# Token-mixing attention narrowed to the 64 keys of each query's own half: score, softmax, transpose, value-mix and constant layouts

A Trainium2 kernel in raw Bass, reviewed for correctness before it was run.

## The reference

~~~python
import numpy as np
import jax
import jax.numpy as jnp
def _softmax(x, axis=-1):
    return jax.nn.softmax(x, axis=axis)
def _gelu(x):
    return jax.nn.gelu(x, approximate=True)
def _silu(x):
    return jax.nn.silu(x)
def _sigmoid(x):
    return jax.nn.sigmoid(x)
def _layernorm(x, axis=-1, eps=1e-05):
    m = jnp.mean(x, axis=axis, keepdims=True)
    v = jnp.var(x, axis=axis, keepdims=True)
    return (x - m) / jnp.sqrt(v + eps)
def _scatter_add(tgt, idx, src, axis=0):
    return tgt.at[idx].add(src)
def _segment_sum(src, seg, n):
    return jax.ops.segment_sum(src, seg, n)
kernel_name = 'mk_audio_tower_d1_tok_audfeat768_r4_c40f69'
def setup_inputs(seed: int=0):
    np.random.seed(seed)
    _w = jnp.asarray
    def _rec_inputs():
        import jax
        import jax.numpy as jnp
        _rk = jax.random.key(seed)
        x = -0.000147625 + 0.999875 * jax.random.normal(jax.random.fold_in(_rk, 1), (64, 256, 192), jnp.float32)
        return x
    x = _rec_inputs()
    def _L0_tok_setup():
        import jax, jax.numpy as jnp
        import numpy as np
        T = 16
        N = 196
        B = 16
        D = 192
        key = jax.random.key(seed)
        k1, k2, k3, k4, k5 = jax.random.split(key, 5)
        return {'x': jax.random.normal(k1, (N, B * T, D), dtype=jnp.float32), 'Wq': jax.random.normal(k2, (T // 2, T), dtype=jnp.float32) * 0.25, 'bq': jax.random.normal(k3, (T // 2,), dtype=jnp.float32) * 0.02, 'Wkv': jax.random.normal(k4, (T, T), dtype=jnp.float32) * 0.25, 'bkv': jax.random.normal(k5, (T // 2,), dtype=jnp.float32) * 0.02}
    _L0_tok_all = _L0_tok_setup()
    _L0_tok_in = {k: v for k, v in _L0_tok_all.items() if k in ('Wq', 'bq', 'Wkv', 'bkv')}
    del _L0_tok_all
    def _L0_attn_setup():
        import jax, jax.numpy as jnp
        import numpy as np
        N_HEAD = 12
        N_KV_HEADS = 3
        KV_REPEAT = 4
        HEAD_DIM = 64
        BLOCK = 256
        SCALE = (HEAD_DIM * 4 / 12) ** (-0.5)
        ROPE_BASE = 10000.0
        def rope_cos_sin(T, d):
            inv_freq = 1.0 / ROPE_BASE ** (jnp.arange(0, d, 2, dtype=jnp.float32) / d)
            t = jnp.arange(T, dtype=jnp.float32)
            freqs = jnp.outer(t, inv_freq)
            return (jnp.cos(freqs), jnp.sin(freqs))
        def apply_rope(x, cos, sin):
            d = x.shape[-1] // 2
            x1, x2 = (x[..., :d], x[..., d:])
            c = cos[None, None]
            s = sin[None, None]
            return jnp.concatenate([x1 * c + x2 * s, -x1 * s + x2 * c], axis=-1)
        key = jax.random.key(seed)
        ks = jax.random.split(key, 5)
        B, T, E = (1, 768, 192)
        x = jax.random.normal(ks[0], (B, T, E), dtype=jnp.float32)
        w = 1.0 / np.sqrt(E)
        Wq = jax.random.normal(ks[1], (E, N_HEAD * HEAD_DIM), dtype=jnp.float32) * w
        Wk = jax.random.normal(ks[2], (E, N_KV_HEADS * HEAD_DIM), dtype=jnp.float32) * w
        Wv = jax.random.normal(ks[3], (E, N_KV_HEADS * HEAD_DIM), dtype=jnp.float32) * w
        Wo = jax.random.normal(ks[4], (N_HEAD * HEAD_DIM, E), dtype=jnp.float32) * w
        return {'x': x, 'Wq': Wq, 'Wk': Wk, 'Wv': Wv, 'Wo': Wo}
    _L0_attn_all = _L0_attn_setup()
    _L0_attn_in = {k: v for k, v in _L0_attn_all.items() if k in ('Wq', 'Wk', 'Wv', 'Wo')}
    del _L0_attn_all
    def _L0_ffn_setup():
        import jax, jax.numpy as jnp
        import numpy as np
        B, S, D_IN, D_HID, D_OUT = (32, 128, 192, 768, 192)
        key = jax.random.key(seed)
        k1, k2, k3, k4 = jax.random.split(key, 4)
        init_k = float(np.sqrt(1.0 / D_IN))
        init_k2 = float(np.sqrt(1.0 / D_HID))
        x = jax.random.normal(k1, (B, S, D_IN), dtype=jnp.float32)
        in_weight = jax.random.uniform(k2, (D_HID, D_IN), dtype=jnp.float32, minval=-init_k, maxval=init_k)
        in_bias = jax.random.uniform(k3, (D_HID,), dtype=jnp.float32, minval=-init_k, maxval=init_k)
        out_weight = jax.random.uniform(k4, (D_HID, D_OUT), dtype=jnp.float32, minval=-init_k2, maxval=init_k2)
        return {'x': x, 'in_weight': in_weight, 'in_bias': in_bias, 'out_weight': out_weight}
    _L0_ffn_all = _L0_ffn_setup()
    _L0_ffn_in = {k: v for k, v in _L0_ffn_all.items() if k in ('in_weight', 'in_bias', 'out_weight')}
    del _L0_ffn_all
    return {'x': x, 'L0_tok_Wq': _L0_tok_in['Wq'], 'L0_tok_bq': _L0_tok_in['bq'], 'L0_tok_Wkv': _L0_tok_in['Wkv'], 'L0_tok_bkv': _L0_tok_in['bkv'], 'L0_attn_Wq': _L0_attn_in['Wq'], 'L0_attn_Wk': _L0_attn_in['Wk'], 'L0_attn_Wv': _L0_attn_in['Wv'], 'L0_attn_Wo': _L0_attn_in['Wo'], 'L0_ffn_in_weight': _L0_ffn_in['in_weight'], 'L0_ffn_in_bias': _L0_ffn_in['in_bias'], 'L0_ffn_out_weight': _L0_ffn_in['out_weight']}
def reference(x, L0_tok_Wq, L0_tok_bq, L0_tok_Wkv, L0_tok_bkv, L0_attn_Wq, L0_attn_Wk, L0_attn_Wv, L0_attn_Wo, L0_ffn_in_weight, L0_ffn_in_bias, L0_ffn_out_weight):
    import jax
    import jax.numpy as jnp
    def _L0_tok_ref(x, Wq, bq, Wkv, bkv):
        import jax, jax.numpy as jnp
        import numpy as np
        T = 16
        N = 196
        B = 16
        D = 192
        n, bt, d = x.shape
        t = Wkv.shape[0]
        b = bt // t
        t2 = t // 2
        scale = 1.0 / np.sqrt(d).astype(np.float32)
        xv = x.reshape(n, b, t, d).transpose(1, 0, 3, 2)
        q = jnp.einsum('bndt,st->bnds', xv, Wq) + bq
        kv_bias = jnp.concatenate([jnp.zeros_like(bkv), bkv])
        kv = jnp.einsum('bndt,st->bnds', xv, Wkv) + kv_bias
        kv = kv.reshape(b, n, d, 2, t2)
        k = kv[:, :, :, 0, :]
        v = kv[:, :, :, 1, :]
        q = q * scale
        attn = jax.nn.softmax(jnp.einsum('bnds,bndr->bnsr', q, k), axis=-1)
        out = q.transpose(0, 1, 3, 2) + jnp.einsum('bnsr,bndr->bnsd', attn, v)
        return out.transpose(1, 0, 2, 3).reshape(n, b * t2, d)
    def _L0_attn_ref(x, Wq, Wk, Wv, Wo):
        import jax, jax.numpy as jnp
        import numpy as np
        N_HEAD = 12
        N_KV_HEADS = 3
        KV_REPEAT = 4
        HEAD_DIM = 64
        BLOCK = 256
        SCALE = (HEAD_DIM * 4 / 12) ** (-0.5)
        ROPE_BASE = 10000.0
        def rope_cos_sin(T, d):
            inv_freq = 1.0 / ROPE_BASE ** (jnp.arange(0, d, 2, dtype=jnp.float32) / d)
            t = jnp.arange(T, dtype=jnp.float32)
            freqs = jnp.outer(t, inv_freq)
            return (jnp.cos(freqs), jnp.sin(freqs))
        def apply_rope(x, cos, sin):
            d = x.shape[-1] // 2
            x1, x2 = (x[..., :d], x[..., d:])
            c = cos[None, None]
            s = sin[None, None]
            return jnp.concatenate([x1 * c + x2 * s, -x1 * s + x2 * c], axis=-1)
        B, T, E = x.shape
        q = (x @ Wq).reshape(B, T, N_HEAD, HEAD_DIM).transpose(0, 2, 1, 3)
        k = (x @ Wk).reshape(B, T, N_KV_HEADS, HEAD_DIM).transpose(0, 2, 1, 3)
        v = (x @ Wv).reshape(B, T, N_KV_HEADS, HEAD_DIM).transpose(0, 2, 1, 3)
        k = jnp.repeat(k, KV_REPEAT, axis=1)
        v = jnp.repeat(v, KV_REPEAT, axis=1)
        cos, sin = rope_cos_sin(T, HEAD_DIM)
        q = apply_rope(q, cos, sin)
        k = apply_rope(k, cos, sin)
        scores = jnp.einsum('bhqd,bhkd->bhqk', q, k) * jnp.float32(SCALE)
        i = jnp.arange(T)
        start = jnp.clip(i - BLOCK // 2, 0, T - BLOCK)
        j = jnp.arange(T)
        valid = (j[None, :] >= start[:, None]) & (j[None, :] < start[:, None] + BLOCK)
        scores = jnp.where(valid[None, None], scores, jnp.float32(-1e+30))
        attn = jax.nn.softmax(scores, axis=-1)
        out = jnp.einsum('bhqk,bhkd->bhqd', attn, v)
        out = out.transpose(0, 2, 1, 3).reshape(B, T, N_HEAD * HEAD_DIM)
        return out @ Wo
    def _L0_ffn_ref(x, in_weight, in_bias, out_weight):
        import jax, jax.numpy as jnp
        import numpy as np
        B, S, D_IN, D_HID, D_OUT = (32, 128, 192, 768, 192)
        lead = x.shape[:-1]
        xt = x.reshape(-1, in_weight.shape[1])
        h = jax.nn.gelu(jnp.einsum('td,hd->th', xt, in_weight) + in_bias, approximate=False)
        out = jnp.einsum('th,ho->to', h, out_weight)
        return out.reshape(*lead, out_weight.shape[1])
    h = _L0_tok_ref(x, L0_tok_Wq, L0_tok_bq, L0_tok_Wkv, L0_tok_bkv)
    h = h + _L0_attn_ref(_layernorm(h, axis=-1), L0_attn_Wq, L0_attn_Wk, L0_attn_Wv, L0_attn_Wo)
    h = h + _L0_ffn_ref(_layernorm(h, axis=-1), L0_ffn_in_weight, L0_ffn_in_bias, L0_ffn_out_weight)
    return h
_drawn_inputs = setup_inputs
def setup_inputs(seed=0):
    import zlib
    import numpy as np
    out = dict(_drawn_inputs(seed))
    spreads = {}
    factors = {'L0_tok_bq': 3.845, 'L0_ffn_in_bias': 3.291}
    for name, (base, spread) in spreads.items():
        noise = np.random.default_rng([zlib.crc32(name.encode()), seed]).standard_normal(out[name].shape)
        drawn = base * np.exp(spread * noise) if base else spread * noise
        out[name] = jnp.asarray(drawn.astype(out[name].dtype))
    for name, factor in factors.items():
        out[name] = (out[name] * factor).astype(out[name].dtype)
    return out
~~~

## The kernel before

This version passed the check below.

Parts that the change does not touch are left out, as marked.

~~~python
from contextlib import ExitStack
import numpy as np
import concourse.bass as bass
from concourse import mybir
ALU = mybir.AluOpType
ACT = mybir.ActivationFunctionType
F32 = mybir.dt.float32
F32R = mybir.dt.float32r
BF16 = mybir.dt.bfloat16
AX_X = mybir.AxisListType.X
P = 128
D = 192
D2 = D - P
DP = 2 * P
T = 16
T2 = T // 2
NH, NKV, HD = 12, 3, 64
REP = NH // NKV
DQ, DKV = NH * HD, NKV * HD
NW = DQ + 2 * P + DKV
V_COLS = slice(NW - DP, NW)
V_OF = DP - DKV
PROJ = (3, 0, 1, 2)
HID = 768
NM = HID // P
SCALE = float(np.float32((HD * 4 / 12) ** -0.5))
TOK_SCALE = float(np.float32(1.0) / np.sqrt(np.float32(D)))
EPS = 1e-5
HEADS = (0, 4, 1, 5, 2, 6, 3, 7, 8, 10, 9, 11)
SLOT = {h: h if h < 8 else (8, 9, 10, 11)[h - 8] for h in range(NH)}
SCORE_ORDER = (8, 4, 9, 5, 0, 6, 1, 7, 2, 10, 3, 11)
BANK_ENDS = (7, 3, 11)
GROUPS = (1, 0, 2)
B32 = 32
NB = P // B32
PIECES = ((0, 8), (8, 4))
NEG = -1e30
HEAD_ROWS = [16 * r + i + 32 * u for r in range(2) for u in range(2) for i in range(16)]
GELU_ORDER = (4, 5, 0, 1, 2, 3)
FFN_BANKS = {True: (0, 2, 1), False: (0, 1, 2)}
SWAP = [(i + 16) % 32 for i in range(32)]
def const_tables():
    inv = (1.0 / np.power(np.float32(10000.0), np.arange(0, HD, 2, dtype=np.float32) / np.float32(HD))).astype(np.float32)
    fr = np.outer(np.arange(P, dtype=np.float32), inv).astype(np.float32)
    cos, sin = np.cos(fr).astype(np.float32), np.sin(fr).astype(np.float32)
    row = np.arange(P)
    blk = (row[:, None] // T2 == row[None, :] // T2)
    def lanes(low, high, factor):
        rows = (np.concatenate([low, high], 1) * np.float32(factor)).astype(np.float32).T[HEAD_ROWS]
        return np.concatenate([rows, rows], 0)
    return {
        "ident": np.eye(P, dtype=np.float32),
        "rope_kc": lanes(cos, cos, 1.0), "rope_ks": lanes(sin, -sin, 1.0),
        "rope_qc": lanes(cos, cos, SCALE), "rope_qs": lanes(sin, -sin, SCALE),
        "score_mask": np.where(blk, 0.0, NEG).astype(np.float32),
        "block_ones": (row[:, None] // T == np.arange(P // 2)[None, :] // T2).astype(np.float32),
        "key_ones": (row[:, None] % (P // 2) // T2 == row[None, :] // T).astype(np.float32),
    }
def program(nc, x, w_tok, b_tok, bq_row, bv_row, w_att1, w_att2, wo, w_in1, w_in2, b_in, w_out,
            c_ident, c_rope_kc, c_rope_ks, c_rope_qc, c_rope_qs, c_mask, c_blk, c_keys, out):
    NSEQ = x.shape[0]
    NP = NSEQ // 2
    with ExitStack() as ctx:
        def sb(name, shape, dt=F32):
            return ctx.enter_context(nc.sbuf_tensor(name, shape, dt))
        def sem(name):
            return ctx.enter_context(nc.semaphore(name))
        RING = [ctx.enter_context(nc.psum_tensor(f"ring{a}", [P, 1536], F32)) for a in range(2)]
        B6 = ctx.enter_context(nc.psum_tensor("bank6", [P, 512], F32))
        B7 = ctx.enter_context(nc.psum_tensor("bank7", [P, 512], F32))
        TOK_QK, TOK_REST = RING[1][:, 0:512], RING[1][:, 512:512 + DP]
        TOK_S, TOK_M, TOK_H = RING[1][:, 512 + DP:1024], B7[:, 0:DP], RING[0][:, 512:512 + 2 * D]
        HIDDEN = (RING[0][:, 1024:1536], B6[:], RING[1][:, 512:1024])
        ATT_Y, ATT_Y0, ATT_YB = RING[1][:, 1024:1024 + D], B6[:, 0:D], B7[:, 0:D]
        RING_0 = (RING[0][:, 0:512], RING[0][:, 512:DQ])
        HEADS_0 = (B7[:], RING[1][:, 1024:1024 + DP])
        LAST_T, LAST_Y = (B7[:], RING[1][:, 0:512], B7[:]), B7[:, 0:D]
        FFN_Y, FFN_Y_END = B6[:, 0:2 * D], (RING[0][:, 0:D], RING[0][:, 512:512 + D])
        FIRST_T = (B6[:], B7[:], RING[0][:, 1024:1536])
        V_MM = RING[0][:, 1024:1536].rearrange("p (a c) -> p a c", a=2)
        ident = sb("ident", [P, P])
        rope_kc, rope_ks, rope_qc, rope_qs = (sb(n, [P, P]) for n in ("rope_kc", "rope_ks", "rope_qc", "rope_qs"))
        smask, blk = sb("smask", [P, P]), sb("blk", [P, P // 2])
        half_neg, warm = sb("half_neg", [P, 2]), sb("warm", [P, 2])
        still = sb("still", [P, 2 * D])
        wrep, blk_keys = sb("wrep", [P, 2 * T2 + T]), sb("blk_keys", [P, P])
        bd_qk, bd_v = sb("bd_qk", [P, P]), sb("bd_v", [P, P])
        bqk_row, bias_rows = sb("bqk_row", [P, DP]), sb("bias_rows", [P, 1])
        bias_sc, bias_qv, t_bias = sb("bias_sc", [P, 1]), sb("bias_qv", [P, P]), sb("t_bias", [P, 2])
        w_raw1, w_raw2 = sb("w_raw1", [P, NW]), sb("w_raw2", [P, NW])
        WH1, WL1, W2S = (sb(n, [P, NW], F32R) for n in ("WH1", "WL1", "W2S"))
        wo_sb = sb("wo_sb", [P, NM, D])
        win_raw = sb("win_raw", [P, 2 * HID])
        FH1, FL1, F2S = (sb(n, [P, HID], F32R) for n in ("FH1", "FL1", "F2S"))
        b_hid, wout_sb = sb("b_hid", [P, NM]), sb("wout_sb", [P, NM, D])
        x_sb = sb("x_sb", [P, 2, 2, D])
        x2_sb = sb("x2_sb", [P, 2, 2 * D2])
        qkT1, qT2, kT2 = sb("qkT1", [P, 2, DP]), sb("qT2", [P, 2, P]), sb("kT2", [P, P])
        t_s, t_e, t_a, t_aT = (sb(n, [P, 2, P]) for n in ("t_s", "t_e", "t_a", "t_aT"))
        t_m = sb("t_m", [P, 2, 2, P // 2])
        t_c, t_d = sb("t_c", [P, 2, P]), sb("t_d", [P, 2, P])
        t_neg, t_sum, t_rs = (sb(n, [P, 2]) for n in ("t_neg", "t_sum", "t_rs"))
        h_next = sb("h_next", [P, 2, D])
        h_cur, h_wait = [sb("h_cur0", [P, D]), sb("h_cur1", [P, D])], sb("h_wait", [P, D])
        st1, mv1, ve1, rs1 = sb("st1", [P, 2, 6]), sb("mv1", [P, 2, 2]), sb("ve1", [P, 2]), sb("rs1", [P, 2])
        xn = sb("xn", [P, 2, DP])
        XH, XL = sb("XH", [P, 2, 2, P], F32R), sb("XL", [P, 2, 2, P], F32R)
        rot_c, rot_s, qkT = (sb(n, [P, 4, 2, 2, P]) for n in ("rot_c", "rot_s", "qkT"))
        m_neg, e_sum, e_rcp = (sb(n, [P, 2, NH]) for n in ("m_neg", "e_sum", "e_rcp"))
        E, EB, ET = (sb(n, [P, 2, NH * P]) for n in ("E", "EB", "ET"))
        v_tok, v_late, OT = sb("v_tok", [P, 2, DKV]), sb("v_late", [P, DKV]), sb("OT", [P, 2, DQ])
        h2, h2_kept = sb("h2", [P, 2, D]), sb("h2_kept", [P, 2, D])
        st2, mv2, ve2, rs2 = sb("st2", [P, 2, 6]), sb("mv2", [P, 2, 2]), sb("ve2", [P, 2]), sb("rs2", [P, 2])
        hn, off2 = sb("hn", [P, 2, DP]), sb("off2", [P, 1])
        HH, HL = sb("HH", [P, 2, 2, P], F32R), sb("HL", [P, 2, 2, P], F32R)
        G, out_sb = sb("G", [P, NM, 2 * P]), sb("out_sb", [P, 2, D])
        s_w0, s_res, s_last, s_last_act = sem("s_w0"), sem("s_res"), sem("s_last"), sem("s_last_act")
        s_keys = sem("s_keys")
        s_const, s_w1, s_w2, s_w3 = sem("s_const"), sem("s_w1"), sem("s_w2"), sem("s_w3")
        s_scaled, s_bd, s_hi, s_lo, s_zero, s_warm = (
            sem(n) for n in ("s_scaled", "s_bd", "s_hi", "s_lo", "s_zero", "s_warm"))
        s_warm_exp, s_padded, s_still, s_low = sem("s_warm_exp"), sem("s_padded"), sem("s_still"), sem("s_low")
        pool_passed, dve_passed = sem("pool_passed"), sem("dve_passed")
        x_loaded = sem("x_loaded")
        qkT_mm, s_mm, m_mm, h_mm = (sem(n) for n in ("qkT_mm", "s_mm", "m_mm", "h_mm"))
        tqk_out, s_masked, s_max = (sem(n) for n in ("tqk_out", "s_masked", "s_max"))
        t_exp, t_rcp, t_norm = sem("t_exp"), sem("t_rcp"), sem("t_norm")
        aT_out, m_out, h_out = sem("aT_out"), sem("m_out"), sem("h_out")
        bias_out, bias_sum = sem("bias_out"), sem("bias_sum")
        ln1_st, ln1_mv, ln1_ve, ln1_rs, xn_out = (
# ... lines 131 to 153 left out
        spill = nc.dram_tensor("spill", (2, P, NH * P), F32, kind="Internal").ap()
# ... lines 155 to 172 left out
        def _(sp):
# ... lines 174 to 178 left out
            def blocks_moved(a, q):
                for k, g in enumerate(GROUPS):
# ... lines 181 to 186 left out
                    sp.dma_start(spill[a, :, c].rearrange("p (j e) -> p j e", j=NB)[:, :, own],
                                 EB[:, a, c].rearrange("p (j e) -> p j e", j=NB)[:, :, own]).then_inc(spilled[k], 16)
                for k, (s0, heads) in enumerate(PIECES):
                    c = slice(s0 * P, (s0 + heads) * P)
# ... lines 191 to 224 left out
            load(0)
            sp.dma_start(blk_keys[:], c_keys).then_inc(s_keys, 16)
            for dst, src in ((smask, c_mask), (ident, c_ident), (rope_kc, c_rope_kc), (rope_ks, c_rope_ks),
                             (rope_qc, c_rope_qc), (rope_qs, c_rope_qs)):
# ... lines 229 to 242 left out
        def _(act):
# ... lines 244 to 255 left out
            def step(p, att, tok, ffn, fin):
# ... lines 257 to 267 left out
                def heads_out(q, banks):
                    for b, c in enumerate((slice(0, 512), slice(512, DQ))):
                        heads = (c.stop - c.start) // P
                        act.wait_ge(pv_mm, 4 * q + b + 1)
                        nc.scalar.copy(OT[:, 0, c].rearrange("p (h i c) -> p h i c", h=heads, i=NB),
                                       banks[b].rearrange("p (i h c) -> p h i c", h=heads, i=NB)).then_inc(OT_out, 1)
                def v_out_of_psum():
                    need(act, pv_mm, 4 * (p - 1) + 2)
                    act.wait_ge(v_mm, p + 1)
                    nc.scalar.copy(v_tok[:], V_MM[:, :, V_OF:DP]).then_inc(v_out, 1)
                def h_added():
                    act.wait_ge(h_mm, n + 1)
                    need(act, xn_out, 2 * n)
                    need(act, h_moved, n)
                    nc.scalar.copy(h_next[:], TOK_H.rearrange("p (a d) -> p a d", a=2)).then_inc(h_out, 1)
                def bias_summed():
                    act.wait_ge(bias_out, p + 1)
                    for a in range(2):
                        nc.scalar.activation(t_d[:, a], t_c[:, a], ACT.Identity,
                                             accum_out=t_bias[:, a:a + 1]).then_inc(bias_sum, 1)
                def residual_kept():
                    act.wait_ge(h_out, p + 1)
                    need(act, h2_out, 2 * p - 1)
                    act.wait_ge(bias_sum, 2 * p + 2)
                    nc.scalar.activation(h_cur[0][:], h_next[:, 0, :], ACT.Identity,
                                         bias=t_bias[:, 0:1]).then_inc(h_kept[0], 1)
                    nc.scalar.activation(h_wait[:], h_next[:, 1, :], ACT.Identity,
                                         bias=t_bias[:, 1:2]).then_inc(h_moved, 1)
                def first_copied(k):
                    g = GROUPS[k]
# ... lines 298 to 300 left out
                    nc.scalar.copy(
                        ET[:, 0, s0 * P:(s0 + heads) * P].rearrange("p (i h c) -> p h i c", i=NB, h=heads)[:, h0:h0 + REP],
                        FIRST_T[k].rearrange("p (h i c) -> p h i c", h=REP, i=NB)).then_inc(first_out, 1)
                def h_normalised():
                    act.wait_ge(ln2_off, p)
# ... lines 306 to 322 left out
                def h_hi():
                    act.wait_ge(hT_mm, p)
                    nc.scalar.copy(HH[:].rearrange("p c a t -> p (c a t)"), B7[:]).then_inc(HH_out, 1)
                def x_hi():
                    act.wait_ge(xT_mm, n + 1)
                    nc.scalar.copy(XH[:].rearrange("p c a t -> p (c a t)"), B7[:]).then_inc(XH_out, 1)
                def exp_warmed():
                    act.wait_ge(s_warm_exp, p + 1)
# ... lines 331 to 419 left out
            for a in range(2):
                act.wait_ge(s_res, a + 1)
                act.dma_start(out[2 * NP - 2 + a, D2:2 * D2], out_sb[D2:2 * D2, a]).then_inc(s_last_act, 16)
        @block.gpsimd
        def _(pool):
            nc.gpsimd.memset(half_neg[:], -0.5).then_inc(s_zero, 1)
            nc.gpsimd.memset(warm[:, 0:1], 0.0).then_inc(s_warm, 1)
            nc.gpsimd.memset(warm[:, 1:2], 0.0).then_inc(s_warm_exp, 1)
            nc.gpsimd.memset(still[:], 0.0).then_inc(s_still, 1)
            def step(p, att, tok, ffn, fin):
                n = p + 1
                def rstd2(done, a):
                    wait_apart(pool, pool_passed, (ln2_mv, done))
                    nc.gpsimd.tensor_scalar(ve2[:, a:a + 1], mv2[:, a, 1:2], EPS, None, ALU.add).then_inc(ln2_ve, 1)
                    pool.wait_ge(ln2_ve, done)
                    nc.gpsimd.tensor_tensor(rs2[:, a:a + 1], ve2[:, a:a + 1], half_neg[:, 0:1],
                                            ALU.pow).then_inc(ln2_rs, 1)
                    if a == 0:
                        wait_apart(pool, pool_passed, (ln2_rs, done))
                        nc.gpsimd.tensor_scalar(off2[:], mv2[:, a, 0:1], rs2[:, a:a + 1], -1.0,
                                                ALU.mult, ALU.mult).then_inc(ln2_off, 1)
                def rotated(a, i, done):
                    b = PROJ[i]
                    pool.wait_ge(rot_out, 4 * p + i + 1)
                    sin = (rope_ks if b == 3 else rope_qs)[:].rearrange("p (o t) -> p o t", o=1).broadcast_to([P, 2, P])
                    nc.gpsimd.tensor_tensor(rot_s[:, b, :, a], rot_s[:, b, :, a], sin, ALU.mult).then_inc(sin_out, 1)
                    pool.wait_ge(sin_out, 8 * p + done)
                    nc.gpsimd.tensor_tensor(qkT[:, b, :, a], rot_c[:, b, :, a], rot_s[:, b, :, a],
                                            ALU.add).then_inc(q_out, 1)
                def probs(a, k, q):
                    g = GROUPS[k]
                    pool.wait_ge(rcp_out, 6 * q + 3 * a + k + 1)
                    e = E[:, a, 512 * g:512 * (g + 1)].rearrange("p (h k) -> p h k", h=REP)
                    r = e_rcp[:, a, REP * g:REP * (g + 1)].rearrange("p (h o) -> p h o", o=1).broadcast_to([P, REP, P])
                    nc.gpsimd.tensor_tensor(e, e, r, ALU.mult).then_inc(prob_out, 1)
                def token_bias():
                    if isinstance(p, int) and p == -1:
                        pool.wait_ge(s_scaled, 5)
                    pool.wait_ge(t_norm, n + 1)
                    need(pool, bias_sum, 2 * n)
                    nc.gpsimd.tensor_tensor(t_c[:], t_a[:], bias_qv[:].rearrange("p (o c) -> p o c", o=1).broadcast_to([P, 2, P]),
                                            ALU.mult).then_inc(bias_out, 1)
                def rstd1():
                    wait_apart(pool, pool_passed, (ln1_mv, 2 * n + 2))
                    nc.gpsimd.tensor_scalar(ve1[:], mv1[:, :, 1], EPS, None, ALU.add).then_inc(ln1_ve, 1)
                    pool.wait_ge(ln1_ve, n + 1)
                    nc.gpsimd.tensor_tensor(rs1[:], ve1[:], half_neg[:], ALU.pow).then_inc(ln1_rs, 1)
                def residual_copied():
                    wait_apart(pool, pool_passed, (h2_out, 2 * p), (res_out, p - 1))
                    nc.gpsimd.tensor_copy(h2_kept[:], h2[:]).then_inc(h2_copied, 1)
                if att and fin:
                    need(pool, sc_mm, 6 * p)
# ... lines 472 to 499 left out
                if isinstance(p, int) and p == -1:
                    pool.wait_ge(s_hi, 2)
                    nc.gpsimd.tensor_tensor(W2S[D2:P, :], w_raw2[D2:P, :], W2S[D2:P, :].bitcast(F32),
                                            ALU.subtract).then_inc(s_low, 1)
                    pool.wait_ge(s_low, 1)
# ... lines 505 to 511 left out
                if isinstance(p, int) and p == -1:
                    pool.wait_ge(s_hi, 4)
                    nc.gpsimd.tensor_tensor(F2S[D2:P, :], win_raw[D2:P, HID:2 * HID], F2S[D2:P, :].bitcast(F32),
                                            ALU.subtract).then_inc(s_low, 1)
                    pool.wait_ge(s_low, 2)
            run(pool, step)
        @block.vector
        def _(dve):
            for a in range(2):
                nc.vector.memset(qT2[(1 - a) * D2:(2 - a) * D2, a, :], 0.0).then_inc(s_padded, 1)
            dve.wait_ge(s_w0, 16 * 2)
            nc.vector.tensor_scalar(wrep[:, 0:T2], wrep[:, 0:T2], TOK_SCALE, None, ALU.mult).then_inc(s_scaled, 1)
            dve.wait_ge(s_scaled, 1)
            blk_v = blk[:].rearrange("p (b s) -> p b s", s=T2)
            for j in range(2):
                nc.vector.tensor_tensor(bd_qk[:, j * (P // 2):(j + 1) * (P // 2)].rearrange("p (b s) -> p b s", s=T2), blk_v,
                                        wrep[:, j * T2:(j + 1) * T2].rearrange("p (o s) -> p o s", o=1).broadcast_to([P, 8, T2]),
                                        ALU.mult).then_inc(s_bd, 1)
            dve.wait_ge(s_w1, 16 * 3)
            nc.vector.tensor_scalar(bias_sc[:], bias_rows[:], TOK_SCALE, None, ALU.mult).then_inc(s_scaled, 1)
            nc.vector.tensor_scalar(bqk_row[:, 0:P], bqk_row[:, 0:P], TOK_SCALE, None, ALU.mult).then_inc(s_scaled, 1)
            nc.vector.memset(bqk_row[:, P:DP], 0.0).then_inc(s_scaled, 1)
            dve.wait_ge(s_scaled, 4)
            nc.vector.tensor_scalar(bias_qv[:], bias_qv[:], bias_sc[:], None, ALU.add).then_inc(s_scaled, 1)
            dve.wait_ge(s_keys, 16)
            nc.vector.tensor_tensor(bd_v[:].rearrange("p (b t) -> p b t", t=T), blk_keys[:].rearrange("p (b t) -> p b t", t=T),
                                    wrep[:, 2 * T2:2 * T2 + T].rearrange("p (o t) -> p o t", o=1).broadcast_to([P, 8, T]),
                                    ALU.mult).then_inc(s_bd, 1)
            def attention_lo():
                dve.wait_ge(s_hi, 1)
                nc.vector.tensor_tensor(WL1[:], w_raw1[:], WH1[:].bitcast(F32), ALU.subtract).then_inc(s_lo, 1)
            def ffn_lo():
                dve.wait_ge(s_hi, 3)
                nc.vector.tensor_tensor(FL1[:], win_raw[:, 0:HID], FH1[:].bitcast(F32), ALU.subtract).then_inc(s_lo, 1)
            def stats(src, st, mv, a, s_st, s_mv, done):
                nc.vector.bn_stats(st[:, a, :], src[:, a, :]).then_inc(s_st, 1)
                wait_apart(dve, dve_passed, (s_st, done))
                nc.vector.bn_aggr(mv[:, a, :], st[:, a, :]).then_inc(s_mv, 1)
            def normalise(src, mean_var, rs, dst, a):
                nc.vector.tensor_scalar(dst[:, a, 0:D], src[:, a, :], mean_var[:, a, 0:1], rs[:, a:a + 1],
                                        ALU.subtract, ALU.mult)
                return nc.vector.tensor_scalar(dst[:, a, D:DP], src[:, a, P:D], mean_var[:, a, 0:1], rs[:, a:a + 1],
                                               ALU.subtract, ALU.mult)
            def step(p, att, tok, ffn, fin):
                n = p + 1
                att_first = isinstance(p, int) and p == 0
                att_last = isinstance(p, int) and p == NP - 1
                def rotate(i):
# ... lines 560 to 562 left out
                    dve.wait_ge(qk_mm, 4 * p + i + 1)
                    src = RING[0][:, 512 * (i % 2):512 * (i % 2 + 1)]
                    cos = (rope_kc if b == 3 else rope_qc)[:].rearrange("p (o t) -> p o t", o=1).broadcast_to([P, 4, P])
                    nc.vector.tensor_tensor(rot_c[:, b].rearrange("p c a t -> p (c a) t"),
                                            src.rearrange("p (x t) -> p x t", t=P), cos, ALU.mult)
                    nc.vector.stream_shuffle(rot_s[:, b].rearrange("p c a t -> p (c a t)"), src, SWAP).then_inc(rot_out, 1)
                def key_max(a, which):
                    for k in which:
                        g = GROUPS[k]
                        dve.wait_ge(sc_mm, 6 * p + 3 * a + k + 1)
                        nc.vector.tensor_reduce(
                            m_neg[:, a, REP * g:REP * (g + 1)],
                            RING[a][:, 512 * g:512 * (g + 1)].rearrange("p (h k) -> p h k", k=P),
                            AX_X, ALU.max, negate=True).then_inc(max_out, 1)
                def blocks_turned(a, k, q):
                    g = GROUPS[k]
# ... lines 579 to 589 left out
                def sums_inverted(a, k, q):
                    g = GROUPS[k]
                    dve.wait_ge(exp_out, 6 * q + 3 * a + k + 1)
                    own = slice(REP * g, REP * (g + 1))
                    nc.vector.reciprocal(e_rcp[:, a, own], e_sum[:, a, own]).then_inc(rcp_out, 1)
                def normalised(k, q):
                    g = GROUPS[k]
                    dve.wait_ge(rcp_out, 6 * q + k + 1)
                    e = E[:, 0, 512 * g:512 * (g + 1)].rearrange("p (h k) -> p h k", h=REP)
                    r = e_rcp[:, 0, REP * g:REP * (g + 1)].rearrange("p (h o) -> p h o", o=1).broadcast_to([P, REP, P])
                    nc.vector.tensor_tensor(e, e, r, ALU.mult).then_inc(norm_out, 1)
                def last_copied(k):
                    g = GROUPS[k]
# ... lines 603 to 605 left out
                    nc.vector.tensor_copy(
                        ET[:, 1, s0 * P:(s0 + heads) * P].rearrange("p (i h c) -> p h i c", i=NB, h=heads)[:, h0:h0 + REP],
                        LAST_T[k].rearrange("p (h i c) -> p h i c", h=REP, i=NB)).then_inc(last_out, 1)
                def heads_out(q, banks=(0, 1), ring=RING[1]):
                    for b in banks:
                        c = (slice(0, 512), slice(512, DQ))[b]
                        heads = (c.stop - c.start) // P
                        dve.wait_ge(pv_mm, 4 * q + 2 + b + 1)
                        nc.vector.tensor_copy(OT[:, 1, c].rearrange("p (h i c) -> p h i c", h=heads, i=NB),
                                              ring[:, c].rearrange("p (i h c) -> p h i c", h=heads, i=NB)
                                              ).then_inc(OT1_out, 1)
                def attention_added(a, done, late=False):
# ... lines 618 to 642 left out
                                            ALU.add).then_inc(res_out, 1)
                def x_lo():
                    dve.wait_ge(XH_out, n + 1)
                    nc.vector.tensor_tensor(XL[:].rearrange("p c a t -> p (c a t)"), B7[:],
                                            XH[:].rearrange("p c a t -> p (c a t)").bitcast(F32),
                                            ALU.subtract).then_inc(XL_out, 1)
                def tok_turned():
                    dve.wait_ge(t_norm, n + 1)
                    need(dve, m_mm, n)
                    nc.vector.transpose(t_aT[:].rearrange("p a (j c) -> p a j c", j=NB),
                                        t_a[:].rearrange("p a (j r) -> p a j r", j=NB)).then_inc(aT_out, 1)
                def tok_mixed():
                    dve.wait_ge(m_mm, n + 1)
                    need(dve, h_mm, n)
                    nc.vector.tensor_tensor(t_m[:].rearrange("p a i s -> p (a i) s"),
                                            TOK_M.rearrange("p (x s) -> p x s", x=4),
                                            bd_qk[:, 0:P // 2].rearrange("p (o s) -> p o s", o=1).broadcast_to([P, 4, P // 2]),
                                            ALU.add).then_inc(m_out, 1)
                def h_stats():
                    dve.wait_ge(h_out, n + 1)
                    for a in range(2):
                        nc.vector.bn_stats(st1[:, a, :], h_next[:, a, :]).then_inc(ln1_st, 1)
                    wait_apart(dve, dve_passed, (ln1_st, 2 * n + 2))
                    for a in range(2):
                        nc.vector.bn_aggr(mv1[:, a, :], st1[:, a, :]).then_inc(ln1_mv, 1)
                def x_normalised():
                    dve.wait_ge(ln1_rs, n + 1)
                    need(dve, xT_mm, n)
                    for a in range(2):
                        normalise(h_next, mv1, rs1, xn, a).then_inc(xn_out, 1)
                def token_qk():
                    dve.wait_ge(qkT_mm, n + 1)
                    if isinstance(p, int) and p == -1:
                        dve.wait_ge(s_bd, 3)
                    nc.vector.tensor_tensor(qkT1[:], TOK_QK.rearrange("p (a c) -> p a c", a=2),
                                            bqk_row[:].rearrange("p (o c) -> p o c", o=1).broadcast_to([P, 2, DP]), ALU.add)
                    for a in range(2):
                        own = slice(a * D2, (a + 1) * D2)
                        nc.vector.tensor_tensor(qT2[own, a, :], TOK_REST[own, 0:P], bqk_row[own, 0:P], ALU.add)
                    nc.vector.tensor_copy(kT2[:], TOK_REST[:, P:DP]).then_inc(tqk_out, 1)
                def token_max():
                    if isinstance(p, int) and p == -1:
                        dve.wait_ge(s_const, 16 * 6)
                    dve.wait_ge(s_mm, n + 1)
                    nc.vector.tensor_tensor(t_s[:], TOK_S.rearrange("p (a c) -> p a c", a=2),
                                            smask[:].rearrange("p (o c) -> p o c", o=1).broadcast_to([P, 2, P]),
                                            ALU.add).then_inc(s_masked, 1)
                    dve.wait_ge(s_masked, n + 1)
                    nc.vector.tensor_reduce(t_neg[:], t_s[:], AX_X, ALU.max, negate=True).then_inc(s_max, 1)
                def token_probs():
                    dve.wait_ge(t_exp, 2 * n + 2)
                    nc.vector.reciprocal(t_rs[:], t_sum[:]).then_inc(t_rcp, 1)
                    dve.wait_ge(t_rcp, n + 1)
                    need(dve, bias_out, n)
                    nc.vector.tensor_tensor(t_a[:], t_e[:], t_rs[:].rearrange("p (a o) -> p a o", o=1).broadcast_to([P, 2, P]),
                                            ALU.mult).then_inc(t_norm, 1)
                def h_lo():
                    dve.wait_ge(HH_out, p)
                    nc.vector.tensor_tensor(HL[:].rearrange("p c a t -> p (c a t)"), B7[:],
                                            HH[:].rearrange("p c a t -> p (c a t)").bitcast(F32),
                                            ALU.subtract).then_inc(HL_out, 1)
                def variance(a, done):
                    wait_apart(dve, dve_passed, (ln2_st, done))
                    nc.vector.bn_aggr(mv2[:, a, :], st2[:, a, :]).then_inc(ln2_mv, 1)
# ... lines 707 to 709 left out
                if att and fin:
# ... lines 711 to 725 left out
                    need(dve, h2_copied, p - 1)
                    attention_added(0, 2 * p - 1, late=True)
                    sums_inverted(0, 0, p)
                    spread(0, 2 * p - 1)
# ... lines 730 to 877 left out
        def _(pe):
            def group(out_ap, terms):
                for i, (lhsT, rhs) in enumerate(terms):
                    last = nc.tensor.matmul(out_ap, lhsT, rhs, start=(i == 0), stop=(i == len(terms) - 1))
                return last
            def step(p, att, tok, ffn, fin):
# ... lines 884 to 992 left out
                def ffn_first(js=(0, 1, 2)):
# ... lines 994 to 997 left out
                    for j in js:
# ... lines 999 to 1007 left out
                        for m in (2 * j, 2 * j + 1):
                            for w, h in ((FH1, h1h), (FL1, h1h), (F2S, h2h)):
                                nc.tensor.matmul(bank[:, (m % 2) * DP:(m % 2 + 1) * DP], w[:, m * P:(m + 1) * P], h,
                                                 start=(m % 2 == 0 and w is FH1), stop=False)
                        if j == 0:
                            pe.wait_ge(HL_out, p)
                        for m in (2 * j, 2 * j + 1):
                            for w, h in ((FH1, h1l), (F2S, h2l)):
                                last = nc.tensor.matmul(bank[:, (m % 2) * DP:(m % 2 + 1) * DP], w[:, m * P:(m + 1) * P], h,
                                                        start=False, stop=(m % 2 == 1 and w is F2S))
                        last.then_inc(hid_mm, 1)
                qk_columns = (slice(0, 4, 2), slice(1, 4, 2))
                def tok_qk():
                    pe.wait_ge(x_loaded, 64 * (n + 1))
# ... lines 1022 to 1025 left out
                    for i in range(2):
                        dst = TOK_REST.rearrange("p (b c) -> p b c", b=4)[:, qk_columns[i]]
                        nc.tensor.matmul(dst, x2_sb[:, i], bd_qk[:], start=True, stop=True)
                    for i in range(2):
                        for a in range(2):
                            dst = TOK_QK[:, a * DP:(a + 1) * DP].rearrange("p (b c) -> p b c", b=4)[:, qk_columns[i]]
                            last = nc.tensor.matmul(dst, x_sb[:, i, a, 0:P], bd_qk[:], start=True, stop=True)
                    last.then_inc(qkT_mm, 1)
                def tok_scores():
                    if isinstance(p, int) and p == -1:
                        pe.wait_ge(s_padded, 2)
                    pe.wait_ge(tqk_out, n + 1)
                    for a in range(2):
                        last = group(TOK_S[:, a * P:(a + 1) * P], (
                            (qkT1[:, a, 0:P], qkT1[:, a, P:DP]), (qT2[:, a], kT2[:])))
                    last.then_inc(s_mm, 1)
                def tok_mix():
                    if first == "tok":
                        pe.wait_ge(s_bd, 3)
                    if att and fin:
                        pe.wait_ge(h2_out, 2 * p - 1)
                    else:
                        need(pe, XL_out, n)
                    pe.wait_ge(aT_out, n + 1)
                    nc.tensor.matmul(TOK_M, bd_v[:], t_aT[:].rearrange("p a c -> p (a c)"),
                                     start=True, stop=True).then_inc(m_mm, 1)
                def tok_h():
                    if att:
                        pe.wait_ge(exp_out, 6 * p + 1)
                    pe.wait_ge(m_out, n + 1)
                    for a in range(2):
                        for i in range(2):
                            last = nc.tensor.matmul(TOK_H[i * (P // 2):(i + 1) * (P // 2), a * D:(a + 1) * D], t_m[:, a, i],
                                                    x_sb[:, i, a], start=True, stop=True)
                    last.then_inc(h_mm, 1)
                def x_turned():
                    for a in range(2):
                        pe.wait_ge(xn_out, 2 * n + a + 1)
                        for c in range(2):
                            last = nc.tensor.transpose(B7[:, (2 * c + a) * P:(2 * c + a + 1) * P],
                                                       xn[:, a, c * P:(c + 1) * P], ident[:])
                    last.then_inc(xT_mm, 1)
                def hn_turned():
# ... lines 1069 to 1074 left out
                    for c in range(2):
                        for a in range(2):
                            last = nc.tensor.transpose(B7[:, (2 * c + a) * P:(2 * c + a + 1) * P],
                                                       hn[:, a, c * P:(c + 1) * P], ident[:])
                    last.then_inc(hT_mm, 1)
                def output(a, q, late=False):
# ... lines 1081 to 1090 left out
                    for t in range(6):
                        if t % 4 == 0:
                            pe.wait_ge(OT_out if a == 0 else OT1_out, 2 * q + t // 4 + 1)
                        last = nc.tensor.matmul(y, OT[:, a, t * P:(t + 1) * P], wo_sb[:, t, :],
                                                start=(t == 0), stop=(t == 5))
                    last.then_inc(y_mm, 1)
                if first == "tok":
                    pe.wait_ge(s_still, 1)
                    kept_warm(2)
                    pe.wait_ge(s_bd, 2)
                if first == "att":
                    pe.wait_ge(s_lo, 1)
# ... lines 1103 to 1199 left out
def laid_out(x, tok_Wq, tok_bq, tok_Wkv, tok_bkv, Wq, Wk, Wv, Wo, in_weight, in_bias, out_weight):
    order = [h * HD + d for h in HEADS for d in range(HD)]
    turned = [h * HD + d for h in HEADS for d in HEAD_ROWS]
    keys = [h * HD + d for h in (0, 1, 2, 2) for d in HEAD_ROWS]
    w_att = np.concatenate([Wq[:, turned], Wk[:, keys], Wv], axis=1)
    w_in = in_weight.T
    return {
        "x": x,
        "w_tok": np.concatenate([np.tile(np.concatenate([tok_Wq.T, tok_Wkv[0:T2].T], axis=1), (P // T, 1)),
                                 np.tile(tok_Wkv[T2:T], (P // T2, 1))], axis=1),
        "b_tok": np.tile(tok_bq[:, None], (P // T2, 1)),
        "bq_row": np.tile(tok_bq[None, :], (P, P // T2)),
        "bv_row": np.tile(tok_bkv[None, :], (P, P // T2)),
        "w_att1": w_att[0:P], "w_att2": np.concatenate([w_att[P:D], w_att[P:D]], axis=0),
        "wo": Wo[order],
        "w_in1": w_in[0:P], "w_in2": np.concatenate([w_in[P:D], w_in[P:D]], axis=0),
        "b_in": in_bias.reshape(NM, P).T,
        "w_out": out_weight,
    }
_INS = ["x", "L0_tok_Wq", "L0_tok_bq", "L0_tok_Wkv", "L0_tok_bkv", "L0_attn_Wq", "L0_attn_Wk", "L0_attn_Wv",
        "L0_attn_Wo", "L0_ffn_in_weight", "L0_ffn_in_bias", "L0_ffn_out_weight"]
def kernel(**inputs):
# ... lines 1222 to 1228 left out
    for name, a in list(given.items()) + list(const_tables().items()):
        a = _np.ascontiguousarray(a)
        arrays[f"in_{name}_dram"] = a
        args.append(nc.dram_tensor(f"in_{name}_dram", a.shape, _mybir.dt.from_np(a.dtype), kind="ExternalInput").ap())
    out = nc.dram_tensor("out_dram", (64, 128, 192), _mybir.dt.float32, kind="ExternalOutput").ap()
# ... lines 1234 to 1237 left out
~~~

## The change

Token attention is block diagonal in blocks of eight, so a query in one half of a sequence never uses keys of the other half. The change computes each half's 64×64 scores as its own matmul, placed on that half's partitions. Mask, softmax, bias product and transpose then work on 64 columns instead of 128. The value weights become two zero-padded copies, one per half, so the mix still gives a full 128-row result, now ordered half first and sequence second.

~~~diff
--- before.py
+++ after.py
@@ -43,9 +43,9 @@
     inv = (1.0 / np.power(np.float32(10000.0), np.arange(0, HD, 2, dtype=np.float32) / np.float32(HD))).astype(np.float32)
     fr = np.outer(np.arange(P, dtype=np.float32), inv).astype(np.float32)
     cos, sin = np.cos(fr).astype(np.float32), np.sin(fr).astype(np.float32)
     row = np.arange(P)
-    blk = (row[:, None] // T2 == row[None, :] // T2)
+    blk = (row[:, None] % (P // 2) // T2 == row[None, 0:P // 2] // T2)
     def lanes(low, high, factor):
         rows = (np.concatenate([low, high], 1) * np.float32(factor)).astype(np.float32).T[HEAD_ROWS]
         return np.concatenate([rows, rows], 0)
     return {
@@ -68,9 +68,9 @@
         RING = [ctx.enter_context(nc.psum_tensor(f"ring{a}", [P, 1536], F32)) for a in range(2)]
         B6 = ctx.enter_context(nc.psum_tensor("bank6", [P, 512], F32))
         B7 = ctx.enter_context(nc.psum_tensor("bank7", [P, 512], F32))
         TOK_QK, TOK_REST = RING[1][:, 0:512], RING[1][:, 512:512 + DP]
-        TOK_S, TOK_M, TOK_H = RING[1][:, 512 + DP:1024], B7[:, 0:DP], RING[0][:, 512:512 + 2 * D]
+        TOK_S, TOK_M, TOK_H = RING[1][:, 512 + DP:512 + DP + P], B7[:, 0:DP], RING[0][:, 512:512 + 2 * D]
         HIDDEN = (RING[0][:, 1024:1536], B6[:], RING[1][:, 512:1024])
         ATT_Y, ATT_Y0, ATT_YB = RING[1][:, 1024:1024 + D], B6[:, 0:D], B7[:, 0:D]
         RING_0 = (RING[0][:, 0:512], RING[0][:, 512:DQ])
         HEADS_0 = (B7[:], RING[1][:, 1024:1024 + DP])
@@ -79,15 +79,15 @@
         FIRST_T = (B6[:], B7[:], RING[0][:, 1024:1536])
         V_MM = RING[0][:, 1024:1536].rearrange("p (a c) -> p a c", a=2)
         ident = sb("ident", [P, P])
         rope_kc, rope_ks, rope_qc, rope_qs = (sb(n, [P, P]) for n in ("rope_kc", "rope_ks", "rope_qc", "rope_qs"))
-        smask, blk = sb("smask", [P, P]), sb("blk", [P, P // 2])
+        smask, blk = sb("smask", [P, P // 2]), sb("blk", [P, P // 2])
         half_neg, warm = sb("half_neg", [P, 2]), sb("warm", [P, 2])
         still = sb("still", [P, 2 * D])
         wrep, blk_keys = sb("wrep", [P, 2 * T2 + T]), sb("blk_keys", [P, P])
-        bd_qk, bd_v = sb("bd_qk", [P, P]), sb("bd_v", [P, P])
+        bd_qk, bd_v = sb("bd_qk", [P, P]), sb("bd_v", [P, 2, P])
         bqk_row, bias_rows = sb("bqk_row", [P, DP]), sb("bias_rows", [P, 1])
-        bias_sc, bias_qv, t_bias = sb("bias_sc", [P, 1]), sb("bias_qv", [P, P]), sb("t_bias", [P, 2])
+        bias_sc, bias_qv, t_bias = sb("bias_sc", [P, 1]), sb("bias_qv", [P, P // 2]), sb("t_bias", [P, 2])
         w_raw1, w_raw2 = sb("w_raw1", [P, NW]), sb("w_raw2", [P, NW])
         WH1, WL1, W2S = (sb(n, [P, NW], F32R) for n in ("WH1", "WL1", "W2S"))
         wo_sb = sb("wo_sb", [P, NM, D])
         win_raw = sb("win_raw", [P, 2 * HID])
@@ -95,11 +95,11 @@
         b_hid, wout_sb = sb("b_hid", [P, NM]), sb("wout_sb", [P, NM, D])
         x_sb = sb("x_sb", [P, 2, 2, D])
         x2_sb = sb("x2_sb", [P, 2, 2 * D2])
         qkT1, qT2, kT2 = sb("qkT1", [P, 2, DP]), sb("qT2", [P, 2, P]), sb("kT2", [P, P])
-        t_s, t_e, t_a, t_aT = (sb(n, [P, 2, P]) for n in ("t_s", "t_e", "t_a", "t_aT"))
+        t_s, t_e, t_a, t_aT = (sb(n, [P, 2, P // 2]) for n in ("t_s", "t_e", "t_a", "t_aT"))
         t_m = sb("t_m", [P, 2, 2, P // 2])
-        t_c, t_d = sb("t_c", [P, 2, P]), sb("t_d", [P, 2, P])
+        t_c, t_d = sb("t_c", [P, 2, P // 2]), sb("t_d", [P, 2, P // 2])
         t_neg, t_sum, t_rs = (sb(n, [P, 2]) for n in ("t_neg", "t_sum", "t_rs"))
         h_next = sb("h_next", [P, 2, D])
         h_cur, h_wait = [sb("h_cur0", [P, D]), sb("h_cur1", [P, D])], sb("h_wait", [P, D])
         st1, mv1, ve1, rs1 = sb("st1", [P, 2, 6]), sb("mv1", [P, 2, 2]), sb("ve1", [P, 2]), sb("rs1", [P, 2])
@@ -456,9 +456,9 @@
                     if isinstance(p, int) and p == -1:
                         pool.wait_ge(s_scaled, 5)
                     pool.wait_ge(t_norm, n + 1)
                     need(pool, bias_sum, 2 * n)
-                    nc.gpsimd.tensor_tensor(t_c[:], t_a[:], bias_qv[:].rearrange("p (o c) -> p o c", o=1).broadcast_to([P, 2, P]),
+                    nc.gpsimd.tensor_tensor(t_c[:], t_a[:], bias_qv[:].rearrange("p (o c) -> p o c", o=1).broadcast_to([P, 2, P // 2]),
                                             ALU.mult).then_inc(bias_out, 1)
                 def rstd1():
                     wait_apart(pool, pool_passed, (ln1_mv, 2 * n + 2))
                     nc.gpsimd.tensor_scalar(ve1[:], mv1[:, :, 1], EPS, None, ALU.add).then_inc(ln1_ve, 1)
@@ -533,11 +533,15 @@
             nc.vector.memset(bqk_row[:, P:DP], 0.0).then_inc(s_scaled, 1)
             dve.wait_ge(s_scaled, 4)
             nc.vector.tensor_scalar(bias_qv[:], bias_qv[:], bias_sc[:], None, ALU.add).then_inc(s_scaled, 1)
             dve.wait_ge(s_keys, 16)
-            nc.vector.tensor_tensor(bd_v[:].rearrange("p (b t) -> p b t", t=T), blk_keys[:].rearrange("p (b t) -> p b t", t=T),
-                                    wrep[:, 2 * T2:2 * T2 + T].rearrange("p (o t) -> p o t", o=1).broadcast_to([P, 8, T]),
-                                    ALU.mult).then_inc(s_bd, 1)
+            for i in range(2):
+                own = slice(i * (P // 2), (i + 1) * (P // 2))
+                nc.vector.tensor_tensor(bd_v[own, i].rearrange("p (b t) -> p b t", t=T),
+                                        blk_keys[own].rearrange("p (b t) -> p b t", t=T),
+                                        wrep[own, 2 * T2:2 * T2 + T].rearrange("p (o t) -> p o t", o=1).broadcast_to([P // 2, 8, T]),
+                                        ALU.mult).then_inc(s_bd, 1)
+                nc.vector.memset(bd_v[(1 - i) * (P // 2):(2 - i) * (P // 2), i], 0.0).then_inc(s_bd, 1)
             def attention_lo():
                 dve.wait_ge(s_hi, 1)
                 nc.vector.tensor_tensor(WL1[:], w_raw1[:], WH1[:].bitcast(F32), ALU.subtract).then_inc(s_lo, 1)
             def ffn_lo():
@@ -648,14 +652,14 @@
                                             ALU.subtract).then_inc(XL_out, 1)
                 def tok_turned():
                     dve.wait_ge(t_norm, n + 1)
                     need(dve, m_mm, n)
-                    nc.vector.transpose(t_aT[:].rearrange("p a (j c) -> p a j c", j=NB),
-                                        t_a[:].rearrange("p a (j r) -> p a j r", j=NB)).then_inc(aT_out, 1)
+                    nc.vector.transpose(t_aT[:].rearrange("p a (j c) -> p a j c", j=2),
+                                        t_a[:].rearrange("p a (j r) -> p a j r", j=2)).then_inc(aT_out, 1)
                 def tok_mixed():
                     dve.wait_ge(m_mm, n + 1)
                     need(dve, h_mm, n)
-                    nc.vector.tensor_tensor(t_m[:].rearrange("p a i s -> p (a i) s"),
+                    nc.vector.tensor_tensor(t_m[:].rearrange("p i a s -> p (i a) s"),
                                             TOK_M.rearrange("p (x s) -> p x s", x=4),
                                             bd_qk[:, 0:P // 2].rearrange("p (o s) -> p o s", o=1).broadcast_to([P, 4, P // 2]),
                                             ALU.add).then_inc(m_out, 1)
                 def h_stats():
@@ -672,9 +676,9 @@
                         normalise(h_next, mv1, rs1, xn, a).then_inc(xn_out, 1)
                 def token_qk():
                     dve.wait_ge(qkT_mm, n + 1)
                     if isinstance(p, int) and p == -1:
-                        dve.wait_ge(s_bd, 3)
+                        dve.wait_ge(s_bd, 6)
                     nc.vector.tensor_tensor(qkT1[:], TOK_QK.rearrange("p (a c) -> p a c", a=2),
                                             bqk_row[:].rearrange("p (o c) -> p o c", o=1).broadcast_to([P, 2, DP]), ALU.add)
                     for a in range(2):
                         own = slice(a * D2, (a + 1) * D2)
@@ -684,18 +688,18 @@
                     if isinstance(p, int) and p == -1:
                         dve.wait_ge(s_const, 16 * 6)
                     dve.wait_ge(s_mm, n + 1)
                     nc.vector.tensor_tensor(t_s[:], TOK_S.rearrange("p (a c) -> p a c", a=2),
-                                            smask[:].rearrange("p (o c) -> p o c", o=1).broadcast_to([P, 2, P]),
+                                            smask[:].rearrange("p (o c) -> p o c", o=1).broadcast_to([P, 2, P // 2]),
                                             ALU.add).then_inc(s_masked, 1)
                     dve.wait_ge(s_masked, n + 1)
                     nc.vector.tensor_reduce(t_neg[:], t_s[:], AX_X, ALU.max, negate=True).then_inc(s_max, 1)
                 def token_probs():
                     dve.wait_ge(t_exp, 2 * n + 2)
                     nc.vector.reciprocal(t_rs[:], t_sum[:]).then_inc(t_rcp, 1)
                     dve.wait_ge(t_rcp, n + 1)
                     need(dve, bias_out, n)
-                    nc.vector.tensor_tensor(t_a[:], t_e[:], t_rs[:].rearrange("p (a o) -> p a o", o=1).broadcast_to([P, 2, P]),
+                    nc.vector.tensor_tensor(t_a[:], t_e[:], t_rs[:].rearrange("p (a o) -> p a o", o=1).broadcast_to([P, 2, P // 2]),
                                             ALU.mult).then_inc(t_norm, 1)
                 def h_lo():
                     dve.wait_ge(HH_out, p)
                     nc.vector.tensor_tensor(HL[:].rearrange("p c a t -> p (c a t)"), B7[:],
@@ -1035,28 +1039,33 @@
                     if isinstance(p, int) and p == -1:
                         pe.wait_ge(s_padded, 2)
                     pe.wait_ge(tqk_out, n + 1)
                     for a in range(2):
-                        last = group(TOK_S[:, a * P:(a + 1) * P], (
-                            (qkT1[:, a, 0:P], qkT1[:, a, P:DP]), (qT2[:, a], kT2[:])))
+                        for k, (q, key) in enumerate(((qkT1[:, a, 0:P], qkT1[:, a, P:DP]), (qT2[:, a], kT2[:]))):
+                            for i in range(2):
+                                own = slice(i * (P // 2), (i + 1) * (P // 2))
+                                last = nc.tensor.matmul(TOK_S[own, a * (P // 2):(a + 1) * (P // 2)], q[:, own], key[:, own],
+                                                        start=(k == 0), stop=(k == 1))
                     last.then_inc(s_mm, 1)
                 def tok_mix():
                     if first == "tok":
-                        pe.wait_ge(s_bd, 3)
+                        pe.wait_ge(s_bd, 6)
                     if att and fin:
                         pe.wait_ge(h2_out, 2 * p - 1)
                     else:
                         need(pe, XL_out, n)
                     pe.wait_ge(aT_out, n + 1)
-                    nc.tensor.matmul(TOK_M, bd_v[:], t_aT[:].rearrange("p a c -> p (a c)"),
-                                     start=True, stop=True).then_inc(m_mm, 1)
+                    for i in range(2):
+                        last = nc.tensor.matmul(TOK_M[:, i * P:(i + 1) * P], bd_v[:, i], t_aT[:].rearrange("p a c -> p (a c)"),
+                                                start=True, stop=True)
+                    last.then_inc(m_mm, 1)
                 def tok_h():
                     if att:
                         pe.wait_ge(exp_out, 6 * p + 1)
                     pe.wait_ge(m_out, n + 1)
                     for a in range(2):
                         for i in range(2):
-                            last = nc.tensor.matmul(TOK_H[i * (P // 2):(i + 1) * (P // 2), a * D:(a + 1) * D], t_m[:, a, i],
+                            last = nc.tensor.matmul(TOK_H[i * (P // 2):(i + 1) * (P // 2), a * D:(a + 1) * D], t_m[:, i, a],
                                                     x_sb[:, i, a], start=True, stop=True)
                     last.then_inc(h_mm, 1)
                 def x_turned():
                     for a in range(2):
@@ -1208,9 +1217,9 @@
         "w_tok": np.concatenate([np.tile(np.concatenate([tok_Wq.T, tok_Wkv[0:T2].T], axis=1), (P // T, 1)),
                                  np.tile(tok_Wkv[T2:T], (P // T2, 1))], axis=1),
         "b_tok": np.tile(tok_bq[:, None], (P // T2, 1)),
         "bq_row": np.tile(tok_bq[None, :], (P, P // T2)),
-        "bv_row": np.tile(tok_bkv[None, :], (P, P // T2)),
+        "bv_row": np.tile(tok_bkv[None, :], (P, P // T2 // 2)),
         "w_att1": w_att[0:P], "w_att2": np.concatenate([w_att[P:D], w_att[P:D]], axis=0),
         "wo": Wo[order],
         "w_in1": w_in[0:P], "w_in2": np.concatenate([w_in[P:D], w_in[P:D]], axis=0),
         "b_in": in_bias.reshape(NM, P).T,
~~~

## The check

The check is the build for the chip, then a run in the instruction-level simulator with its race detector on. The run must end, and the outputs must be finite and agree with the reference within bounds. The ways it can end:

A. it passes
B. a data race: two accesses to the same memory (SBUF, PSUM or DRAM) that nothing orders, a PSUM bank conflict among them
C. a semaphore race: a wait that different increments can meet, or an increment or clear that is not ordered with a wait and can change what the wait sees
D. deadlock or hang: instructions wait on each other for ever, whether the build finds the cycle, the simulator stops, or the run times out
E. NaN or inf turns up in an output or on the way
F. wrong values: finite, but they differ from the reference by more than the check allows
G. a read of memory that was never written or still holds another tile's data, or an access out of bounds
H. the build refuses the kernel: no space, an operand or instruction that the hardware rules do not allow, or a check of the builder such as low-precision accumulation
I. the chip stops the program with an error

## The review, before the run

**Scores in PSUM (least trusted place).** `tok_scores` now keeps two accumulation groups open at once in one bank. For each `a` the order is k=0 on partitions 0-63, k=0 on 64-127, then k=1 on each half.
- Both k=0 matmuls carry `start=True`. The Trainium skill's PSUM page says such a start clears written-bits over the bank, but only in the 32-partition quadrants it writes.
- The halves cover quadrants 0-1 and 2-3. The start for i=1 therefore leaves the bits of i=0 alone, and both k=1 matmuls add.
- For `a=1` the starts clear bits in the columns of `a=0`, but those sums are complete and the data stays.
- A model that cleared the bank over all partitions would lose the first term. That is the main way this could go wrong.
- Output at partition 64 with 64 stationary columns is already used by `tok_h`, also in plain F32.

`TOK_S` is now columns 768:896 of `RING[1]`, a subset of its old range, so it overlaps nothing new. `s_mm` sits on the last of eight in-order matmuls, and DVE waits `s_mm, n + 1`.

**Mask and indices.** Row (i,b,s) uses `row % 64 // 8 = b`. Column (b',r) uses `c // 8 = b'`. The shape is [128,64], matching `smask`. Every row keeps eight unmasked keys, so the maximum and the sum stay finite and nonzero.

**Transpose.** The VectorE page says this transpose works in 32×32 blocks.
- `t_aT[32*pb+c, a, 32*j+r] = t_a[32*pb+r, a, 32*j+c]`, and only j = pb % 2 is nonzero.
- Partition (i, key) with column (query within half i) is exactly what the mix needs.
- j=2 over 64 columns gives blocks of 32.

**Value mix.** `bd_v[:, i]` holds weights on half i and zeros on the other half.
- The written regions are `bd_v[0:64,0]`, `bd_v[64:128,0]`, `bd_v[64:128,1]` and `bd_v[0:64,1]`. All four quarters are initialised.
- `t_aT` is fully written and finite, so its product with zero is zero.
- `TOK_M[:, i*P:(i+1)*P]` has columns (a,s), so the whole order is (i,a,s).
- `t_m` is written as `p i a s -> p (i a) s` and read as `t_m[:, i, a]`, which agree.
- The two `start=True` matmuls write disjoint columns and never accumulate, as `tok_qk` already does. `m_mm` still rises once per trip.

**Semaphores.** `s_bd` rises by 2 for `bd_qk` and 2×2 for `bd_v`, which is 6.
- PE and DVE both wait for 6. The early PE wait for 2 still means `bd_qk`, because all increments come from DVE in order.
- `s_scaled` still reaches 5, and `s_const` still counts six loads.
- Nothing in the new setup waits on PE, so there is no cycle.

**Reuse in flight.** The guards are unchanged.
- `t_aT` is guarded by `need(dve, m_mm, n)`, now on the second mix matmul, which finishes after the first.
- `t_m` is guarded by `h_mm`.
- `t_a` is guarded by `bias_out`, plus DVE's own wait on `t_rcp`.
- `t_c` is guarded by `bias_sum`.
- `TOK_M` in bank 7 is entered under the same `XL_out` or `h2_out` waits.

**Bias path.** `bv_row` is tiled 128//8//2 = 8 times, giving 64 columns, and matches `bias_qv` [P,64]. `t_a * bias_qv` and its sum over 64 keys equal the old sum, since the dropped columns were zeros.

**Operand rules.** In the `bd_v` setup, `blk_keys[own]`, `wrep[own, ...]` and the output all start at partition 0 or all at 64. The cross-quadrant hang on the VectorE page therefore does not arise. `wrep` columns 16:32 lie outside the columns scaled in place. Net SBUF use falls.

**Omitted lines.** The exponential and the constant loads are not shown. Neighbouring code addresses these tiles as `t_d[:, a]` or whole, which fits the new widths. A literal 128-column slice there would break, but nothing visible suggests one.

**Numerics.** The same products are kept. Only exact zeros are removed from sums, so rounding barely moves.

Chances: A 0.89, B 0.02, C 0.01, D 0.01, E 0.01, F 0.03, G 0.01, H 0.02, I 0.00.
Forecast: A

## The result

The version passed the check. It also gave the right result on a Trainium2 chip.

## Which parts matter

Each of these was run through the same check:

- the change without its part at lines 460 to 653 (from `nc.gpsimd.tensor_tensor(t_c[:], t_a[:], bias_qv[:].rearrange("p (o c) `) of the kernel before: was refused by the build ("AssertionError: Failed to broadcast [[64, 128], [64, 1], [1, 64]] to [128, 2, 128] /   line 517, in _: run(pool, step) /   line 164, in run: step(-1, False, True, False, False)")
- the change without its part at lines 697 to 1044 (from `nc.vector.tensor_tensor(t_a[:], t_e[:], t_rs[:].rearrange("p (a o) -> `) of the kernel before: was refused by the build ("AssertionError: tensor_tensor free size mismatch: AP[0] has 128 elements per partition, AP[2] has 256 elements per partition /   line 880, in _: run(dve, step) /   line 164, in run: step(-1, False, True, False, False)")
- the change without its part at lines 1050 to 1212 (from `nc.tensor.matmul(TOK_M, bd_v[:], t_aT[:].rearrange("p a c -> p (a c)")`) of the kernel before: was refused by the build ("AssertionError: in_.size() = 16384, out.size() = 8192 in_.shape = (128, 128), out.shape = (128, 64) /   line 1241, in kernel: program(nc, *args, out) /   line 242, in program: @block.scalar")

## Why

The check passed and the chip gave the right result. The three runs with a part left out were all refused by the build over sizes, so they show that the narrowed shapes belong together. None of them reached the arithmetic, so what follows about order and layout rests on the code and on the pass of the whole.

**Two open groups in one bank.** For each `a`, the loop is `for k, (q, key) in enumerate(...)` with `for i in range(2)` inside. The issue order is k=0 on partitions 0-63, k=0 on 64-127, then k=1 on each. Both k=0 matmuls carry `start=(k == 0)`. The page "PSUM — Partial Sum Buffer" of the Trainium skill gives the clearing as one bank by the 32-partition quadrants written. The halves use quadrants 0-1 and 2-3, so neither start clears the other's bits, and both k=1 matmuls add.

A small slip here would be to make `k` the outermost loop, over `a`. The start for `a=1` would then clear the bits of `a=0` in the same quadrants before its k=1 matmul. On a Trainium2 chip that matmul would overwrite the first 128 channels' sum, giving finite wrong values (not run).

**The transpose.** `t_a` and `t_aT` have 64 columns, viewed with `j=2`, so blocks are 32 wide. Output partition block pb and column block j receive input row block pb and column block j. This equals the true transpose within a half when j is pb % 2. In the other case both are zero, because attention stays inside blocks of eight. With wider attention blocks crossing 32 rows the same line would be wrong (not run).

**The value mix.** `bd_v[own, i]` takes the weights and the memset fills `bd_v[(1 - i) * (P // 2):(2 - i) * (P // 2), i]`, so all four quarters are written. Keys of the other half meet zero weights. `TOK_M[:, i*P:(i+1)*P]` has order (i, a, s), and `t_m[:, i, a]` reads that order.

Leaving the old `t_m[:, a, i]` in `tok_h` would swap the mixing matrices of sequence 0's second half and sequence 1's first half. The shapes are equal, so no size check would object (not run).

**Semaphores.** `s_bd` gets 2 from `bd_qk` and 4 from `bd_v`. Both `dve.wait_ge(s_bd, 6)` and `pe.wait_ge(s_bd, 6)` follow that total. With both left at 3, no wait on `s_bd` in the printed code would cover the last three writes of `bd_v` before the mix reads them (not run). `m_mm` and `s_mm` still rise once per trip, on the last matmul.

**What the left-out parts decide.**
- Without the first part, the bias product is refused: `Failed to broadcast [[64, 128], [64, 1], [1, 64]] to [128, 2, 128]`.
- Without the second, `tensor_tensor free size mismatch: AP[0] has 128 elements per partition, AP[2] has 256 elements per partition` stops the DVE program, so the old `tok_scores` is not judged.
- Without the third, the error comes from `@block.scalar`, with `in_.shape = (128, 128), out.shape = (128, 64)`. This fits the old `bv_row` against the narrowed `bias_qv`. The old mix matmul is not judged.

The evidence does not settle whether the start order, the `t_m` index or the count of 6 would each have failed alone.

## On a chip

The simulator follows the written-bits of PSUM, so its pass leaves open whether silicon clears them by quadrant in the same way; the skill's PSUM page reports that as measured on trn2. The result on a Trainium2 chip was right. How much margin the order has on other runs or inputs is shown by nothing here.

## The review in hindsight

The review was right. The deciding step was to name the score accumulation as the least trusted place and write out its issue order. It closed the place with "The halves cover quadrants 0-1 and 2-3. The start for i=1 therefore leaves the bits of i=0 alone".

It also followed the (i, a, s) order from `TOK_M` through `t_m` to `tok_h`, the one layout change whose old and new forms have equal shapes and so cannot be caught by a size check. It counted `s_bd` to 6 and found all four quarters of `bd_v` written.

Its conditional remark on the left-out lines, that a literal 128-column slice there would break, was the proper limit, and the pass closes it. One step rests on unprinted code: that the masked entries are exact zeros after the exponential. The mask value `NEG = -1e30` makes this plausible, and the pass agrees. No real flaw shows.

## What to carry to other kernels

When one matmul is split into several over partition halves, write out the issue order and check each start against the quadrants and the bank of every group still open. On trn2 the written-bits of groups in different quadrants of one bank are independent, while a start in the same bank and quadrants makes an open group's next matmul without a start overwrite its sum. When a change narrows tiles, size checks can catch a mismatched width, as in the three refusals. An index swap between two dimensions of equal size has to be traced by hand from writer to reader.
